# A change to a kernel

A Trainium2 kernel in raw Bass. Each change is traced through the code before it is run; then its result is given, and at the end why.

## The inputs

From the reference program:

~~~python
kernel_name = 'mk_decoder_preln_d1_seqx_r8_e9bd60'
~~~

The reference program's inputs, by name, type and shape:

~~~text
x: float32 [16, 56, 512]
ctx_4096: float32 [16, 1500, 512]
L0_attn_wq: float32 [512, 512]
L0_attn_wk: float32 [512, 128]
L0_attn_wv: float32 [512, 128]
L0_attn_wo: float32 [512, 512]
L0_xattn_Wq_d: float32 [512, 64]
L0_xattn_W_qk: float32 [64, 512]
L0_xattn_Wkv_d: float32 [512, 32]
L0_xattn_Wv_u: float32 [32, 512]
L0_ffn_gate: float32 [8, 16]
L0_ffn_kernel: float32 [512, 512]
L0_ffn_bias: float32 [512]
L0_ffn_lora_A: float32 [16, 32, 512]
L0_ffn_lora_B: float32 [16, 512, 32]
L0_ffn_lora_A_shared: float32 [32, 512]
L0_ffn_lora_B_shared: float32 [512, 32]
~~~

## The kernel

This version passes the check below. Parts that the changes do not touch are left out, as marked.

~~~python
from contextlib import ExitStack
import concourse.bass as bass
from concourse import mybir
F32 = mybir.dt.float32
F32R = mybir.dt.float32r
ALU = mybir.AluOpType
ACT = mybir.ActivationFunctionType
AX = mybir.AxisListType
B, S, D = 16, 56, 512
PAIRS = B // 2
SLOT = 64
CH = D // 128
G, R, HD = 8, 4, 16
H, L = 16, 32
LQ = D // 8
NK = 1500
KT = NK // 4
KC = 125
KG = KT // KC
HN = H * S
HALF = HN // 2
ROWT = HN // 128
KP = NK // 3
PIECES = ROWT * 3
RANK, NL = 32, 16
EPS = 1e-5
NEG = -1e30
PR = 8
STB = 2
MXB = 3
GROUPS = 2 * KG
ADDS = 4 * KG - 1
LOOP_BODIES = 2
FIRST_LOOPED, LAST_LOOPED = 1, 6
IDENT_MADE, MASKS_MADE, PADS_MADE, ALL_MADE = 2, 6, 10, 12
PIECES_IN = [3, 2, 4, 3, 0, 0, 0, 3, 4, 1, 3, 0]
STEPS = [
    [("Ah", "a"), ("M", 2), ("L0", "n"), ("M", 1), ("A", "a"), ("AS", "a"), ("N0", "n")],
    [("CT", "a"), ("M", 1), ("T1", "n")],
    [("K", "n"), ("M", 1), ("Qh", "n"), ("M", 3), ("Q1", "n")],
    [("M", 1), ("S0", "n"), ("S1", "n"), ("S2", "n"), ("S3", "n"), ("SM0", "n"), ("NM", "m"), ("SM1", "n")],
    [("SE0", "n"), ("Ah", "b"), ("MT", "m"), ("A", "b"), ("SE1", "n"), ("V", "n"), ("SN0", "n")],
# ... lines 43 to 50 left out
BANK = {"Ah": (1, 0), "A": (1, 0), "CT": (1, 0), "MT": (0, 1), "T1": 1, "K": 1, "Qh": 0, "Q1": 0,
# ... lines 52 to 54 left out
def steps_of(i, g):
    done = sum(PIECES_IN[g // GROUPS * GROUPS:g + 1])
    done += sum(w for h in range(g // GROUPS * GROUPS, g) for name, w in STEPS[h] if name == "M")
    for name, w in STEPS[g]:
        if name == "M":
            if 2 * i + g // GROUPS < B:
                yield name, range(done, done + w)
            done += w
            continue
        n = {"n": i + 1, "f": i - 1, "a": 2 * i + 1, "b": 2 * i + 2, "m": 2 * i, "o": 2 * i + 1}[w]
        if 0 <= n < (PAIRS if w in "nf" else B):
            yield name, n
def pieces_within(g):
    done = sum(PIECES_IN[g // GROUPS * GROUPS:g])
    done += sum(w for h in range(g // GROUPS * GROUPS, g) for name, w in STEPS[h] if name == "M")
    return range(done, done + PIECES_IN[g])
def decoder_layer(nc, x, ctx_t, wq, wk, wv, wo, wq_d, w_qk, wkv_d, wv_u, gate_t, kern, bias,
                  lora_a, lora_b, lora_as, lora_bs, out):
    with ExitStack() as stack:
        rates = {}
        def sb(name, shape, dt=F32):
            return stack.enter_context(nc.sbuf_tensor(name, shape, dt))
        def bank(name):
            return stack.enter_context(nc.psum_tensor(name, [128, 512], F32))
        def sem(name, per_pair):
            s = stack.enter_context(nc.semaphore(name))
            rates[s.name] = per_pair * LOOP_BODIES
            return s
        ctx_sb = sb("ctx_sb", [128, 2, CH, NK])
        wq_sb = sb("wq_sb", [128, CH, D])
        wk_sb = sb("wk_sb", [128, CH, 128])
# ... lines 86 to 96 left out
        q_st = sb("q_st", [98, 2, 2, HN], F32R)
        q_hl = sb("q_hl", [128, 2, 2, HN // 4], F32R)
        p_ring = sb("p_ring", [KC, PR, HALF])
        acc = sb("acc", [KC, 2, H, 128])
# ... lines 101 to 103 left out
        x_sb = sb("x_sb", [128, 2, D])
# ... lines 105 to 111 left out
        vhat = sb("vhat", [128, 2, G // 2, 2 * HD])
# ... lines 113 to 127 left out
        ident = sb("ident", [128, 128])
        ones = sb("ones", [128, L])
        gmask = sb("gmask", [128, G])
        e8 = sb("e8", [128, 8])
        cmask = sb("cmask", [128, S])
        minus_half = sb("minus_half", [128, 1])
        eps_col = sb("eps_col", [128, 1])
        g8 = sb("g8", [128, PAIRS])
        gkron = sb("gkron", [128, PAIRS, 8])
        spare = ctx_sb[:, 1, :, :].rearrange("p c k -> p (c k)")
        lora_raw = [spare[:, 0:2048], spare[:, 2048:4096]]
        lora_eff = [p_ring[0:64, :, :].rearrange("p a b -> p (a b)"),
                    acc[0:64, :, :, :].rearrange("p a h s -> p (a h s)")]
        st_ps = [bank(f"st_ps{n}") for n in range(STB)]
        mx_ps = [bank(f"mx_ps{n}") for n in range(MXB)]
        pv_ps = bank("pv_ps")
        mi_ps = [bank(f"mi_ps{n}") for n in range(2)]
        a_eff = nc.dram_tensor("a_eff", [PAIRS, D, RANK], F32).ap()
        b_eff = nc.dram_tensor("b_eff", [PAIRS, RANK, D], F32).ap()
        x_in = [sem(f"x_in{n}", 16) for n in range(2)]
        ctx_in = [sem(f"ctx_in{n}", 16) for n in range(2)]
        ab_in = sem("ab_in", 32)
        for s in x_in + ctx_in:
            rates[s.name] = 32
        w_attn = sem("w_attn", 0)
        w_out = sem("w_out", 0)
        w_latent = sem("w_latent", 0)
        w_cross = sem("w_cross", 0)
        w_ffn = sem("w_ffn", 0)
        raw_in = sem("raw_in", 0)
        eff_out = sem("eff_out", 0)
# ... lines 159 to 162 left out
        q_in = [sem(f"q_in{n}", 0) for n in range(2)]
        for s in q_in:
            rates[s.name] = 16 * 12
        y_out = sem("y_out", 32)
        pool_c = sem("pool_c", 0)
        dve_c = sem("dve_c", 0)
        lora_ps = sem("lora_ps", 0)
        lora_sb = sem("lora_sb", 0)
        ln = [sem("ln0", 3), sem("ln1", 4), sem("ln2", 5)]
        ln_eps = [sem(f"ln_eps{n}", 1) for n in range(3)]
        x3_base = sem("x3_base", 1)
        ln_pow = [sem(f"ln_pow{n}", 1) for n in range(3)]
        st_done = sem("st_done", 48)
# ... lines 176 to 199 left out
        qh_hi = sem("qh_hi", 1)
        qh_lo = sem("qh_lo", 1)
# ... lines 202 to 209 left out
        t3_sb = sem("t3_sb", 1)
        f1_sb = sem("f1_sb", 1)
        f2_sb = sem("f2_sb", 1)
        def step_bank(name, n):
            b = BANK[name]
            return mi_ps[b[n % 2] if isinstance(b, tuple) else b]
        def lora_bank(q):
            return [*st_ps, *mx_ps, pv_ps][q % 6]
        block = stack.enter_context(nc.Block())
        def counter(at):
            def due(s, count):
                assert count > 0
                return count if at[0] is None else at[0] * rates[s.name] + count
            return due
        def run_bodies(eng, at, body):
            body(0)
            with eng.Fori(0, (LAST_LOOPED - FIRST_LOOPED + 1) // LOOP_BODIES) as rnd:
                at[0] = rnd
                for i in range(FIRST_LOOPED, FIRST_LOOPED + LOOP_BODIES):
                    body(i)
                at[0] = None
            for i in range(LAST_LOOPED + 1, PAIRS + 1):
                body(i)
        @block.sync
        def _(sp):
            at = [None]
            due = counter(at)
            dma = sp.dma_start
            def pair_index(n):
                return n if at[0] is None else at[0] * LOOP_BODIES + n
            def batch_index(b):
                return b if at[0] is None else at[0] * (2 * LOOP_BODIES) + b
            def load_x(n):
                if n >= 2:
                    sp.wait_ge(ln[1], due(ln[1], 4 * (n - 2) + 1))
                for h in range(2):
                    dma(x_sb[h * SLOT:h * SLOT + S, n % 2, :], x[pair_index(n), h]).then_inc(x_in[n % 2], 16)
            def load_ctx(b):
                if b >= 2:
                    sp.wait_ge(ps["A"], due(ps["A"], b - 1))
                dma(ctx_sb[:, b % 2, :, :],
                    ctx_t[batch_index(b)].rearrange("(p c) k -> p c k", c=CH)).then_inc(ctx_in[b % 2], 16)
            def load_ab(n):
                dma(a_sb[:, :, 0:RANK],
                    a_eff[pair_index(n)].rearrange("(c p) r -> p c r", p=128)).then_inc(ab_in, 16)
                dma(b_sb[0:RANK, :], b_eff[pair_index(n)]).then_inc(ab_in, 16)
            def spread_ct(b):
                for part, dst in ((0, 0), (1, L), (0, 2 * L)):
                    if dst == 0:
                        sp.wait_ge(a_hi, due(a_hi, b + 1))
                    if dst == L:
                        sp.wait_ge(a_lo, due(a_lo, b + 1))
                    for t in range(4):
                        dma(c_st[dst:dst + L, b % 4, t * KT:(t + 1) * KT].bitcast(F32),
                            ct_hl[t * L:(t + 1) * L, part, :].bitcast(F32)).then_inc(cst_in[b % 4], 16)
            def spread_q(n):
                for part, dst in ((0, 0), (0, L), (1, 2 * L)):
                    if dst == 0:
                        sp.wait_ge(qh_hi, due(qh_hi, n + 1))
                    if part == 1:
                        sp.wait_ge(qh_lo, due(qh_lo, n + 1))
                    for t in range(4):
                        dma(q_st[dst:dst + L, n % 2, :, t * 4 * S:(t + 1) * 4 * S].bitcast(F32),
                            q_hl[t * L:(t + 1) * L, part, :, :].bitcast(F32)).then_inc(q_in[n % 2], 16)
            def spread_m(b):
                sp.wait_ge(mt_sb, due(mt_sb, b + 1))
                for part in range(2):
                    dma(q_st[96 + part:97 + part, b // 2 % 2, b % 2, :].bitcast(F32)
                        .rearrange("a (j p) -> a j p", p=128),
                        m_t[part * ROWT:(part + 1) * ROWT, :]).then_inc(m_in[b % 2], 16)
            def store_y(n):
                sp.wait_ge(f2_sb, due(f2_sb, n + 1))
                for h in range(2):
                    dma(out[pair_index(n), h], x3n[h * SLOT:h * SLOT + S, :]).then_inc(y_out, 16)
            sp.wait_ge(dve_c, due(dve_c, 1))
            load_x(0)
            for c in range(2):
                dma(wq_sb[:, 2 * c:2 * c + 2, :], wq[c * 256:(c + 1) * 256, :].rearrange("(c p) n -> p c n", p=128))\
                    .then_inc(w_attn, 16)
            dma(wk_sb[:, :, :], wk.rearrange("(c p) n -> p c n", p=128)).then_inc(w_attn, 16)
            dma(wv_sb[:, :, :], wv.rearrange("(c p) n -> p c n", p=128)).then_inc(w_attn, 16)
            dma(wkv_sb[:, :, :], wkv_d.rearrange("(p c) n -> p c n", c=CH)).then_inc(w_latent, 16)
            for k in range(2):
                dma(lora_raw[k], (lora_a, lora_b)[k].rearrange("n (e f) r -> (n e) (f r)", e=8)).then_inc(raw_in, 16)
            dma(g8[:, :], gate_t).then_inc(raw_in, 16)
            load_ctx(0)
            dma(wo_sb[:, :, :], wo.rearrange("(r p) n -> p r n", p=128)).then_inc(w_out, 16)
            dma(wqd_sb[:, :, :], wq_d.rearrange("(c p) n -> p c n", p=128)).then_inc(w_cross, 16)
            for half in range(2):
                dma(wqk_sb[half * LQ:(half + 1) * LQ, :], w_qk).then_inc(w_cross, 16)
            for t in range(4):
                dma(wvu_sb[t * L:(t + 1) * L, :], wv_u).then_inc(w_cross, 16)
            spread_ct(0)
            sp.wait_ge(lora_ps, due(lora_ps, 8))
            load_ctx(1)
            dma(kern_sb[:, :, :], kern.rearrange("(c p) n -> p c n", p=128)).then_inc(w_ffn, 16)
            sp.wait_ge(pool_c, due(pool_c, PADS_MADE))
            dma(a_sb[:, :, RANK:2 * RANK], lora_as.rearrange("(c p) r -> p c r", p=128)).then_inc(w_ffn, 16)
            dma(b_sb[RANK:2 * RANK, :], lora_bs).then_inc(w_ffn, 16)
            dma(b_sb[2 * RANK:2 * RANK + 1, :], bias).then_inc(y_out, 16)
            sp.wait_ge(eff_out, due(eff_out, 32))
            spread_q(0)
            def body(i):
                if 2 * i + 2 < B:
                    load_x(i + 1)
                    load_ctx(2 * i + 2)
                for g in range(2 * GROUPS):
                    for name, n in steps_of(i, g):
                        if name == "A":
                            spread_ct(n)
                            if n % 2 and n + 2 < B:
                                load_ctx(n + 2)
                        elif name == "MT":
                            spread_m(n)
                        elif name == "Y":
                            load_ab(n)
                        elif name == "H":
                            spread_q(n)
                        elif name == "F2":
                            store_y(n)
            run_bodies(sp, at, body)
            sp.wait_ge(y_out, due(y_out, 32 * PAIRS + 16))
        @block.tensor
        def _(pe):
            at = [None]
            due = counter(at)
            mm = pe.matmul
            def four_transposes(bank_, src):
                for c in range(4):
                    last = pe.transpose(bank_[:, c * 128:(c + 1) * 128], src[:, c * 128:(c + 1) * 128], ident[:, :])
                return last
            def queries(o, heads):
                for r in heads:
                    for c in range(CH):
                        last = mm(o[:, r * 128:(r + 1) * 128], wq_sb[:, c, r * 128:(r + 1) * 128],
                                  xnt[:, c, :], start=(c == 0), stop=(c == CH - 1))
                return last
            def latents(o, slot, chunks):
                for c in chunks:
                    for t in range(4):
                        last = mm(o[t * L:(t + 1) * L, 0:KT], wkv_sb[:, c, :],
                                  ctx_sb[:, slot, c, t * KT:(t + 1) * KT], start=(c == 0), stop=(c == CH - 1))
                return last
            def step(name, n, i=0, g=0):
                if name == "M":
                    for p in n:
# ... lines 356 to 434 left out
                elif name == "Ah":
                    if n % 2 == 0 and n:
                        pe.wait_ge(s1_sb, due(s1_sb, 2 * n + 3))
                    pe.wait_ge(ctx_in[slot], due(ctx_in[slot], 16 * (n // 2 + 1)))
                    latents(o, slot, (0, 1))
                    return
# ... lines 441 to 446 left out
                elif name == "MT":
# ... lines 448 to 451 left out
                    if n % 2 and n + 1 < B:
                        pe.wait_ge(qh_lo, due(qh_lo, n // 2 + 2))
                    pe.wait_ge(nm_step, due(nm_step, 3 * n + 3))
                    last = pe.transpose(o[0:2 * ROWT, 0:128],
# ... lines 456 to 499 left out
            def scores(b, g, t):
                unit = b * 24 + g * 4 + t
                half, k = g // KG, g % KG
                if g == 0 and t == 0:
                    pe.wait_ge(m_in[b % 2], due(m_in[b % 2], 32 * (b // 2 + 1)))
                if unit >= STB:
                    pe.wait_ge(exp_done, due(exp_done, unit - STB + 1))
                mm(st_ps[unit % STB][0:KC, 0:HALF], c_st[:, b % 4, t * KT + k * KC:t * KT + (k + 1) * KC],
                   q_st[:, b // 2 % 2, b % 2, half * HALF:(half + 1) * HALF],
                   start=True, stop=True).then_inc(st_done, 1)
            def sums(b, g):
                half, k = g // KG, g % KG
                pe.wait_ge(exp_done, due(exp_done, b * 24 + g * 4 + 4))
                if g == 0:
                    pe.wait_ge(ct_sb, due(ct_sb, b + 1))
                if k == 0 and b * 2 + half:
                    pe.wait_ge(ox_sb, due(ox_sb, b * 2 + half))
                for t in range(4):
                    unit = b * 24 + g * 4 + t
                    last = mm(pv_ps[t * L:(t + 1) * L, 0:HALF], c_nat[:, b % 4, k, t * L:(t + 1) * L],
                              p_ring[:, unit % PR, :], start=(k == 0), stop=(k == KG - 1))
                last.then_inc(pv_done, 1)
            def maxima(b, p):
                j, k = p // 3, p % 3
                if p == 0:
                    pe.wait_ge(cst_in[b % 4], due(cst_in[b % 4], 16 * 12 * (b // 4 + 1)))
                    pe.wait_ge(q_in[b // 2 % 2], due(q_in[b // 2 % 2], 16 * 12 * (b // 4 + 1)))
                if b * PIECES + p >= MXB:
                    pe.wait_ge(red_done, due(red_done, b * PIECES + p - MXB + 1))
                mm(mx_ps[(b * PIECES + p) % MXB][:, 0:KP], q_st[0:96, b // 2 % 2, b % 2, j * 128:(j + 1) * 128],
                   c_st[0:96, b % 4, k * KP:(k + 1) * KP], start=True, stop=True).then_inc(mx_done, 1)
            def lora_factors(since, until):
                pe.wait_ge(raw_in, due(raw_in, 16 * 3))
                pe.wait_ge(dve_c, due(dve_c, 4))
                for q in range(since, until):
                    if q >= 6:
                        pe.wait_ge(lora_sb, due(lora_sb, q - 5))
                    mm(lora_bank(q)[0:64, :], gkron[:, :, :].rearrange("p i e -> p (i e)"),
                       lora_raw[q // 4][:, q % 4 * 512:(q % 4 + 1) * 512], start=True, stop=True)\
                        .then_inc(lora_ps, 1)
            pe.wait_ge(pool_c, due(pool_c, IDENT_MADE))
            step("T1", 0)
            pe.wait_ge(w_attn, due(w_attn, 16 * 4))
            for name in ("K", "Qh", "Q1", "S0", "S1", "S2", "S3"):
                step(name, 0)
            pe.wait_ge(s1_sb, due(s1_sb, 4))
            pe.wait_ge(w_latent, due(w_latent, 16))
            for name in ("Ah", "A", "V", "CT"):
                step(name, 0)
            lora_factors(0, 6)
            for name in ("P0", "P1", "P2", "P3", "O1"):
                step(name, 0)
            lora_factors(6, 8)
            pe.wait_ge(w_out, due(w_out, 16))
            step("Wh", 0)
            step("W1", 0)
            step("T2", 0)
            pe.wait_ge(w_cross, due(w_cross, 16 * 7))
            pe.wait_ge(pool_c, due(pool_c, PADS_MADE))
            for name in ("CQ", "H"):
                step(name, 0)
            pe.wait_ge(w_ffn, due(w_ffn, 16 * 3))
            pe.wait_ge(y_out, due(y_out, 16))
            pe.wait_ge(lora_sb, due(lora_sb, 8))
            pe.wait_ge(pool_c, due(pool_c, ALL_MADE))
            def body(i):
                for g in range(2 * GROUPS):
                    part, gg = g // GROUPS, g % GROUPS
                    bs, bm = 2 * i - 1 + part, 2 * i + part
                    todo = pieces_within(g) if bm < B else []
                    bl, gl = (bs, gg - 1) if gg else (bs - 1, GROUPS - 1)
                    for t in range(4):
                        if 0 <= bs < B:
                            scores(bs, gg, t)
                        for p in todo[t:t + 1]:
                            maxima(bm, p)
                        if t == 1 and 0 <= bl < B:
                            sums(bl, gl)
                    for name, n in steps_of(i, g):
                        step(name, n, i, g)
            run_bodies(pe, at, body)
        @block.scalar
        def _(act):
            at = [None]
            due = counter(at)
            def copy(dst, src, scale=1.0):
                return act.activation(dst, src, ACT.Copy, scale=scale)
            def step(name, n, i=0, g=0):
                if name == "XC":
                    act.wait_ge(ln[1], due(ln[1], 4 * n + 4))
                    if n + 2 >= PAIRS:
                        act.wait_ge(f2_sb, due(f2_sb, n))
                    copy(x3[:, :], x2_sb[:, n % 2, :]).then_inc(x3_base, 1)
                    return
# ... lines 594 to 596 left out
                if name in ("SE0", "SE1"):
                    k = int(name[2])
                    rows = p1[:, k * 2 * G:(k + 1) * 2 * G, 0:S]
                    act.wait_ge(soft, due(soft, 4 * n + 2 * k + 2))
                    act.activation(rows, rows, ACT.Exp).then_inc(soft_e, 1)
                    return
                o = step_bank(name, n)
                act.wait_ge(ps[name], due(ps[name], n + 1))
                if name == "T1":
                    copy(xnt[:, :, :].rearrange("p c s -> p (c s)"), o[:, :]).then_inc(t1_sb, 1)
# ... lines 607 to 624 left out
                elif name == "H":
                    if n >= 2:
                        act.wait_ge(st_done, due(st_done, 24 * (2 * n - 2)))
                    if n:
                        act.wait_ge(q_in[(n - 1) % 2], due(q_in[(n - 1) % 2], 16 * 12 * ((n - 1) // 2 + 1)))
                    copy(q_hl[:, 0, :, :].rearrange("p b (j s) -> p b j s", s=S),
                         o[:, 0:448].rearrange("p (j b s) -> p b j s", j=4, b=2)).then_inc(qh_hi, 1)
                elif name == "A":
                    if n:
                        act.wait_ge(a_lo, due(a_lo, n))
                    copy(ct_f[:, :], o[:, 0:KT]).then_inc(a_f, 1)
                elif name == "CT":
                    copy(c_nat[:, n % 4, :, :].rearrange("p k l -> p (k l)"), o[0:KC, 0:KG * 128])\
                        .then_inc(ct_sb, 1)
                elif name == "MT":
                    if n:
                        act.wait_ge(m_in[(n - 1) % 2], due(m_in[(n - 1) % 2], 32 * ((n - 1) // 2 + 1)))
                    copy(m_t[:, :], o[0:2 * ROWT, 0:128]).then_inc(mt_sb, 1)
                elif name == "Y":
# ... lines 644 to 647 left out
                elif name == "T3":
                    copy(xnt[:, :, :].rearrange("p c s -> p (c s)"), o[:, :]).then_inc(t3_sb, 1)
                elif name == "F1":
                    copy(ax_t[0:2 * RANK, :], o[0:2 * RANK, 0:128]).then_inc(f1_sb, 1)
            def exponentials(b, g):
                half = g // KG
                for t in range(4):
                    unit = b * 24 + g * 4 + t
                    act.wait_ge(st_done, due(st_done, unit + 1))
                    old = unit - PR
                    if old >= 0:
                        act.wait_ge(pv_done, due(pv_done, old // 4 + 1))
                        act.wait_ge(acc_done, due(acc_done, old // 12 * ADDS + max(old % 12, 1)))
                    act.activation(p_ring[:, unit % PR, :], st_ps[unit % STB][0:KC, 0:HALF], ACT.Exp,
                                   scale=float(L) ** -0.5).then_inc(exp_done, 1)
            def out_of_sums(b, half):
                act.wait_ge(pv_done, due(pv_done, b * 6 + half * KG + KG))
                if b % 2 == 0 and half == 0 and b:
                    act.wait_ge(ps["Y"], due(ps["Y"], b // 2))
                copy(ox[:, half * 8:half * 8 + 8, b % 2, :],
                     pv_ps[:, 0:HALF].rearrange("p (h s) -> p h s", h=8)).then_inc(ox_sb, 1)
            act.wait_ge(dve_c, due(dve_c, 2))
            def lora_out(since, until):
                for q in range(since, until):
                    act.wait_ge(lora_ps, due(lora_ps, q + 1))
                    copy(lora_eff[q // 4][:, q % 4 * 512:(q % 4 + 1) * 512], lora_bank(q)[0:64, :])\
                        .then_inc(lora_sb, 1)
            for name in ("T1", "Q1", "SE0", "SE1", "A", "V", "CT"):
                step(name, 0)
            lora_out(0, 6)
            for name in ("P0", "P1", "P2", "P3", "O1"):
                step(name, 0)
            lora_out(6, 8)
            act.wait_ge(lora_sb, due(lora_sb, 8))
            for k, dst in enumerate((a_eff, b_eff)):
                act.dma_start(dst.rearrange("i (e f) r -> (i e) (f r)", e=8), lora_eff[k][:, 0:2048])\
                    .then_inc(eff_out, 16)
            for name in ("T2", "CQ", "H"):
                step(name, 0)
            act.wait_ge(eff_out, due(eff_out, 32))
            def body(i):
                for g in range(2 * GROUPS):
                    part, gg = g // GROUPS, g % GROUPS
                    bs = 2 * i - 1 + part
                    if 0 <= bs < B:
                        exponentials(bs, gg)
                    bl, gl = (bs, gg - 1) if gg else (bs - 1, GROUPS - 1)
                    if 0 <= bl < B and gl % KG == KG - 1:
                        out_of_sums(bl, gl // KG)
                    for name, n in steps_of(i, g):
                        step(name, n, i, g)
            run_bodies(act, at, body)
        @block.vector
        def _(ve):
            at = [None]
            due = counter(at)
            def statistics(which, n, src):
                s = ln[which]
                k = (3 * n, 4 * n + 1, 5 * n + 2)[which]
                ve.bn_stats(stats[:, which, 0:6], src).then_inc(s, 1)
                ve.wait_ge(s, due(s, k + 1))
                ve.tensor_copy(stats[:, which, 6:7], eps_col[:, :])
                ve.bn_aggr(mv[:, which, :], stats[:, which, 0:6]).then_inc(s, 1)
            def normalise(which, n, src, dst):
                ve.wait_ge(ln_pow[which], due(ln_pow[which], n + 1))
                ve.tensor_scalar(dst, src, mv[:, which, 0:1], rstd[:, which, 1:2], ALU.subtract, ALU.mult)\
                    .then_inc(ln[which], 1)
            def step(name, n, i=0, g=0):
                if name == "M":
                    for p in n:
                        reduce_piece(2 * i + g // GROUPS, p)
                    return
                slot = n % 2
                if name == "L0":
                    ve.wait_ge(x_in[slot], due(x_in[slot], 32 * (n // 2 + 1)))
                    statistics(0, n, x_sb[:, slot, :])
                elif name == "N0":
                    normalise(0, n, x_sb[:, slot, :], xn[:, :])
                elif name == "N1":
                    normalise(1, n, x2_sb[:, slot, :], xn[:, :])
                elif name == "N2":
# ... lines 729 to 748 left out
                if name == "K":
                    for b in range(2):
                        k = o[:, b * SLOT:b * SLOT + S].unsqueeze(1).to_broadcast([128, G, S])
                        ve.tensor_tensor(khat[:, b, :, :], k, gmask[:, :].unsqueeze(2).to_broadcast([128, G, S]),
                                         ALU.mult).then_inc(k_sb, 1)
                elif name in ("S0", "S1", "S2", "S3"):
                    r = int(name[1])
# ... lines 756 to 758 left out
                elif name == "W1":
                    if n >= 2:
                        ve.wait_ge(x3_base, due(x3_base, n - 1))
                    ve.tensor_tensor(x2_sb[:, slot, :], o[:, :], x_sb[:, slot, :], ALU.add).then_inc(ln[1], 1)
                    ve.wait_ge(ln[1], due(ln[1], 4 * n + 1))
                    statistics(1, n, x2_sb[:, slot, :])
                elif name == "H":
                    ve.wait_ge(qh_hi, due(qh_hi, n + 1))
                    hi = q_hl[:, 0, :, :].rearrange("p b (j s) -> p b j s", s=S)
                    lo = q_hl[:, 1, :, :].rearrange("p b (j s) -> p b j s", s=S)
                    ve.tensor_tensor(lo, o[:, 0:448].rearrange("p (j b s) -> p b j s", j=4, b=2), hi.bitcast(F32),
                                     ALU.subtract).then_inc(qh_lo, 1)
                elif name == "DT":
                    ve.reciprocal(r_den[:, :], o[:, 0:H * L:L]).then_inc(r_sb, 1)
                elif name == "YT":
                    ve.wait_ge(y_out, due(y_out, 32 * n + 16))
                    ve.wait_ge(r_sb, due(r_sb, n + 1))
                    ve.tensor_tensor(x3n[:, :].rearrange("p (h d) -> p h d", d=L),
                                     o[:, :].rearrange("p (h d) -> p h d", d=L),
                                     r_den[:, :].unsqueeze(2).to_broadcast([128, H, L]), ALU.mult).then_inc(ln[2], 1)
                    ve.wait_ge(ln[2], due(ln[2], 5 * n + 1))
                    ve.wait_ge(x3_base, due(x3_base, n + 1))
# ... lines 781 to 785 left out
            def softmax(n, k):
                rows = p1[:, k * 2 * G:(k + 1) * 2 * G, 0:S]
                most = sm[:, 0, k * 2 * G:(k + 1) * 2 * G]
                ve.wait_ge(s1_sb, due(s1_sb, 4 * n + 2 * k + 2))
                ve.tensor_reduce(most, rows, AX.X, ALU.max).then_inc(soft, 1)
                ve.wait_ge(soft, due(soft, 4 * n + 2 * k + 1))
                ve.tensor_tensor(rows, rows, most.unsqueeze(2).to_broadcast([128, 2 * G, S]), ALU.subtract)\
                    .then_inc(soft, 1)
            def softmax_end(n, k):
                rows = p1[:, k * 2 * G:(k + 1) * 2 * G, 0:S]
                total, inverse = (sm[:, j, k * 2 * G:(k + 1) * 2 * G] for j in (1, 2))
                ve.wait_ge(soft_e, due(soft_e, 2 * n + k + 1))
                ve.tensor_reduce(total, rows, AX.X, ALU.add).then_inc(soft_n, 1)
                ve.wait_ge(soft_n, due(soft_n, 6 * n + 3 * k + 1))
                ve.reciprocal(inverse, total).then_inc(soft_n, 1)
                ve.wait_ge(soft_n, due(soft_n, 6 * n + 3 * k + 2))
                ve.tensor_tensor(rows, rows, inverse.unsqueeze(2).to_broadcast([128, 2 * G, S]), ALU.mult)\
                    .then_inc(soft_n, 1)
# ... lines 804 to 818 left out
            def reduce_piece(b, p):
                unit = b * PIECES + p
                ve.wait_ge(mx_done, due(mx_done, unit + 1))
                ve.tensor_reduce(mx_p[:, p:p + 1], mx_ps[unit % MXB][:, 0:KP], AX.X, ALU.max).then_inc(red_done, 1)
            def negated_maxima(b):
                ve.wait_ge(red_done, due(red_done, (b + 1) * PIECES))
                ve.tensor_reduce(nm[:, :], mx_p[:, :].rearrange("p (j k) -> p j k", k=3), AX.X, ALU.max, negate=True)\
                    .then_inc(nm_step, 1)
                ve.wait_ge(nm_step, due(nm_step, 3 * b + 1))
                if b:
                    ve.wait_ge(ps["MT"], due(ps["MT"], b))
                ve.tensor_copy(nm_hl[:, 0, :], nm[:, :]).then_inc(nm_step, 1)
                ve.wait_ge(nm_step, due(nm_step, 3 * b + 2))
                ve.tensor_tensor(nm_hl[:, 1, :], nm[:, :], nm_hl[:, 0, :].bitcast(F32), ALU.subtract)\
                    .then_inc(nm_step, 1)
            ve.memset(x_sb[:, :, :], 0.0).then_inc(dve_c, 1)
            ve.memset(vhat[:, :, :, :], 0.0)
            ve.memset(eps_col[:, :], EPS)
            ve.memset(minus_half[:, :], -0.5).then_inc(dve_c, 1)
            step("L0", 0)
            step("N0", 0)
            ve.wait_ge(pool_c, due(pool_c, IDENT_MADE))
            ve.tensor_reduce(gmask[:, :], ident[:, :].rearrange("p (g d) -> p g d", d=HD), AX.X, ALU.add)
            ve.tensor_reduce(e8[:, :], ident[:, :].rearrange("p (a e) -> p e a", e=8), AX.X, ALU.add)\
                .then_inc(dve_c, 1)
            ve.wait_ge(dve_c, due(dve_c, 3))
            step("K", 0)
            ve.wait_ge(pool_c, due(pool_c, MASKS_MADE))
            for name in ("S0", "S1", "S2", "S3"):
                step(name, 0)
            ve.wait_ge(raw_in, due(raw_in, 16 * 3))
            ve.tensor_tensor(gkron[:, :, :], g8[:, :].unsqueeze(2).to_broadcast([128, PAIRS, 8]),
                             e8[:, :].unsqueeze(1).to_broadcast([128, PAIRS, 8]), ALU.mult).then_inc(dve_c, 1)
            for name in ("SM0", "SM1", "SN0", "SN1", "AS"):
                step(name, 0)
            for name in ("W1", "N1", "H"):
                step(name, 0)
            def body(i):
                if i == PAIRS:
                    add_up_last()
                for g in range(2 * GROUPS):
                    part, gg = g // GROUPS, g % GROUPS
                    bm = 2 * i + part
                    if bm < B:
                        for p in pieces_within(g):
                            reduce_piece(bm, p)
                    for name, n in steps_of(i, g):
                        step(name, n, i, g)
            run_bodies(ve, at, body)
        @block.gpsimd
        def _(po):
            at = [None]
            due = counter(at)
            def add_up(b, half, since=1, until=ADDS):
                if 0 <= b < B:
                    base = (b * 2 + half) * ADDS
                    dst = acc[:, b // 2 % 2, half * 8:(half + 1) * 8, b % 2 * SLOT:b % 2 * SLOT + S]
                for k in range(since, until + 1):
                    if 0 <= b < B:
                        unit = (b * 2 + half) * 12 + k
                        po.wait_ge(exp_done, due(exp_done, unit + 1))
                        if k == 1:
                            first = p_ring[:, (unit - 1) % PR, :].rearrange("p (h s) -> p h s", s=S)
                        else:
                            po.wait_ge(acc_done, due(acc_done, base + k - 1))
                            first = dst
                        po.tensor_tensor(dst, first, p_ring[:, unit % PR, :].rearrange("p (h s) -> p h s", s=S),
                                         ALU.add).then_inc(acc_done, 1)
            def power(which, n):
                if not 0 <= n < PAIRS:
                    return
                po.wait_ge(ln[which], due(ln[which], (3 * n + 2, 4 * n + 3, 5 * n + 4)[which]))
                po.tensor_tensor(rstd[:, which, 0:1], mv[:, which, 1:2], eps_col[:, :], ALU.add)\
                    .then_inc(ln_eps[which], 1)
                po.wait_ge(ln_eps[which], due(ln_eps[which], n + 1))
                po.tensor_tensor(rstd[:, which, 1:2], rstd[:, which, 0:1], minus_half[:, :], ALU.pow)\
                    .then_inc(ln_pow[which], 1)
            made = [0]
            def make(instruction):
                made[0] += 1
                instruction.then_inc(pool_c, 1)
                po.wait_ge(pool_c, due(pool_c, made[0]))
            make(po.memset(ident[:, :], 0.0))
            make(po.affine_select(out=ident[:, :], in_=ident[:, :], compare_op=ALU.not_equal, fill=1.0,
                                  base=0, pattern=[[-1, 128]], channel_multiplier=1))
            assert made[0] == IDENT_MADE
            po.wait_ge(dve_c, due(dve_c, 2))
            power(0, 0)
            make(po.memset(cmask[:, :], 0.0))
            for h in range(2):
                half_mask = cmask[h * SLOT:(h + 1) * SLOT, :]
                make(po.affine_select(out=half_mask, in_=half_mask, compare_op=ALU.is_ge, fill=NEG, base=0,
                                      pattern=[[-1, S]], channel_multiplier=1))
            make(po.memset(p1[:, :, S:SLOT], 0.0))
            assert made[0] == MASKS_MADE
            make(po.memset(ones[:, :], 1.0))
            make(po.memset(y_t[:, :, :], 0.0))
            make(po.memset(ax_t[64:96, :], 1.0))
            make(po.memset(b_sb[64:96, :], 0.0))
            assert made[0] == PADS_MADE
            make(po.memset(c_st[96:98, :, :].bitcast(F32), 1.0))
            power(1, 0)
            po.wait_ge(eff_out, due(eff_out, 32))
            make(po.memset(acc[:, :, :, :], 1.0))
            assert made[0] == ALL_MADE
            def body(i):
                power(0, i + 1)
                if i < PAIRS:
                    for half in range(2):
                        add_up(2 * i - 1, half)
                add_up(2 * i, 0)
                power(1, i + 1)
                add_up(2 * i, 1, until=3)
                power(2, i - 1)
                add_up(2 * i, 1, since=4)
            run_bodies(po, at, body)
def kernel(**inputs):
    import numpy as np
    import concourse.bacc as bacc
    from concourse.bass_utils import run_bass_kernel_spmd
    a = {k: np.asarray(v) for k, v in inputs.items()}
    arrays = {
        "x": a["x"].reshape(PAIRS, 2, S, D),
        "ctx_t": a["ctx_4096"].transpose(0, 2, 1),
        "wq": a["L0_attn_wq"].reshape(D, G, R, HD).transpose(0, 2, 1, 3).reshape(D, D),
        "wk": a["L0_attn_wk"],
        "wv": a["L0_attn_wv"],
        "wo": a["L0_attn_wo"].reshape(G, R, HD, D).transpose(1, 0, 2, 3).reshape(D, D),
        "wq_d": a["L0_xattn_Wq_d"],
# ... lines 948 to 960 left out
    for name, value in arrays.items():
        value = np.ascontiguousarray(value)
        feed[f"in_{name}"] = value
        ins[name] = nc.dram_tensor(f"in_{name}", value.shape, mybir.dt.from_np(value.dtype), kind="ExternalInput").ap()
    out = nc.dram_tensor("out_y", (PAIRS, 2, S, D), F32, kind="ExternalOutput").ap()
# ... lines 966 to 969 left out
~~~

## The check

Each version is built for the chip and then run in the instruction-level simulator with its race detector on. The run must end, and the outputs must be finite and agree with the reference within bounds. A version can fail by a data race, a semaphore race, a deadlock, NaN or inf, wrong values, a read of memory that it has not written, or a refusal by the build. The simulator fills memory that was never written with NaN and refuses most reads of bytes that still belong to an earlier tile. The race detector takes semaphore waits and drains, with what follows from them, as order. Queue order serves between TensorE's matmuls and transposes, except in the row-tile case below; on another engine it does not order a compute instruction's write after an earlier compute instruction's read, whatever the distance. It also counts as data races, when nothing orders them, two engines on one PSUM bank and 32-partition quadrant, reads included; two matmuls from different row tiles of one tiling mode into one bank and quadrant; and two Pool instructions in which different Q7 cores both read or both write the same 16 partitions, the cores being counted from each operand's start partition. A wait on an engine's compute instruction covers its earlier compute instructions. Most reads of SBUF or PSUM bytes last written under another tensor's name are refused, padding included.

## Change 1, to the kernel above

~~~diff
--- before.py
+++ after.py
@@ -32,7 +32,7 @@
 ADDS = 4 * KG - 1
 LOOP_BODIES = 2
 FIRST_LOOPED, LAST_LOOPED = 1, 6
-IDENT_MADE, MASKS_MADE, PADS_MADE, ALL_MADE = 2, 6, 10, 12
+IDENT_MADE, MASKS_MADE, PADS_MADE, CST_MADE, ALL_MADE = 2, 6, 10, 11, 12
 PIECES_IN = [3, 2, 4, 3, 0, 0, 0, 3, 4, 1, 3, 0]
 STEPS = [
     [("Ah", "a"), ("M", 2), ("L0", "n"), ("M", 1), ("A", "a"), ("AS", "a"), ("N0", "n")],
@@ -131,6 +131,7 @@
         e8 = sb("e8", [128, 8])
         cmask = sb("cmask", [128, S])
         minus_half = sb("minus_half", [128, 1])
+        table = sb("table", [128, 1])
         eps_col = sb("eps_col", [128, 1])
         g8 = sb("g8", [128, PAIRS])
         gkron = sb("gkron", [128, PAIRS, 8])
@@ -147,7 +148,9 @@
         x_in = [sem(f"x_in{n}", 16) for n in range(2)]
         ctx_in = [sem(f"ctx_in{n}", 16) for n in range(2)]
         ab_in = sem("ab_in", 32)
-        for s in x_in + ctx_in:
+        for s in x_in:
+            rates[s.name] = 16
+        for s in ctx_in:
             rates[s.name] = 32
         w_attn = sem("w_attn", 0)
         w_out = sem("w_out", 0)
@@ -166,6 +169,7 @@
         y_out = sem("y_out", 32)
         pool_c = sem("pool_c", 0)
         dve_c = sem("dve_c", 0)
+        gk_done = sem("gk_done", 0)
         lora_ps = sem("lora_ps", 0)
         lora_sb = sem("lora_sb", 0)
         ln = [sem("ln0", 3), sem("ln1", 4), sem("ln2", 5)]
@@ -213,6 +217,9 @@
         def step_bank(name, n):
             b = BANK[name]
             return mi_ps[b[n % 2] if isinstance(b, tuple) else b]
+        def spread_first_q(dma, part, dst, t):
+            dma(q_st[dst:dst + L, 0, :, t * 4 * S:(t + 1) * 4 * S].bitcast(F32),
+                q_hl[t * L:(t + 1) * L, part, :, :].bitcast(F32)).then_inc(q_in[0], 16)
         def lora_bank(q):
             return [*st_ps, *mx_ps, pv_ps][q % 6]
         block = stack.enter_context(nc.Block())
@@ -242,8 +249,7 @@
             def load_x(n):
                 if n >= 2:
                     sp.wait_ge(ln[1], due(ln[1], 4 * (n - 2) + 1))
-                for h in range(2):
-                    dma(x_sb[h * SLOT:h * SLOT + S, n % 2, :], x[pair_index(n), h]).then_inc(x_in[n % 2], 16)
+                dma(x_sb[:, n % 2, :], x[pair_index(n)].rearrange("b s d -> (b s) d")).then_inc(x_in[n % 2], 16)
             def load_ctx(b):
                 if b >= 2:
                     sp.wait_ge(ps["A"], due(ps["A"], b - 1))
@@ -281,19 +287,19 @@
                 sp.wait_ge(f2_sb, due(f2_sb, n + 1))
                 for h in range(2):
                     dma(out[pair_index(n), h], x3n[h * SLOT:h * SLOT + S, :]).then_inc(y_out, 16)
-            sp.wait_ge(dve_c, due(dve_c, 1))
             load_x(0)
+            dma(wk_sb[:, :, :], wk.rearrange("(c p) n -> p c n", p=128)).then_inc(w_attn, 16)
             for c in range(2):
                 dma(wq_sb[:, 2 * c:2 * c + 2, :], wq[c * 256:(c + 1) * 256, :].rearrange("(c p) n -> p c n", p=128))\
                     .then_inc(w_attn, 16)
-            dma(wk_sb[:, :, :], wk.rearrange("(c p) n -> p c n", p=128)).then_inc(w_attn, 16)
             dma(wv_sb[:, :, :], wv.rearrange("(c p) n -> p c n", p=128)).then_inc(w_attn, 16)
             dma(wkv_sb[:, :, :], wkv_d.rearrange("(p c) n -> p c n", c=CH)).then_inc(w_latent, 16)
+            load_ctx(0)
+            dma(g8[:, :], gate_t).then_inc(raw_in, 16)
             for k in range(2):
                 dma(lora_raw[k], (lora_a, lora_b)[k].rearrange("n (e f) r -> (n e) (f r)", e=8)).then_inc(raw_in, 16)
-            dma(g8[:, :], gate_t).then_inc(raw_in, 16)
-            load_ctx(0)
             dma(wo_sb[:, :, :], wo.rearrange("(r p) n -> p r n", p=128)).then_inc(w_out, 16)
+            load_x(1)
             dma(wqd_sb[:, :, :], wq_d.rearrange("(c p) n -> p c n", p=128)).then_inc(w_cross, 16)
             for half in range(2):
                 dma(wqk_sb[half * LQ:(half + 1) * LQ, :], w_qk).then_inc(w_cross, 16)
@@ -302,16 +308,20 @@
             spread_ct(0)
             sp.wait_ge(lora_ps, due(lora_ps, 8))
             load_ctx(1)
+            sp.wait_ge(qh_hi, due(qh_hi, 1))
+            for t in range(4):
+                spread_first_q(dma, 0, 0, t)
+            for t in range(2):
+                spread_first_q(dma, 0, L, t)
             dma(kern_sb[:, :, :], kern.rearrange("(c p) n -> p c n", p=128)).then_inc(w_ffn, 16)
             sp.wait_ge(pool_c, due(pool_c, PADS_MADE))
             dma(a_sb[:, :, RANK:2 * RANK], lora_as.rearrange("(c p) r -> p c r", p=128)).then_inc(w_ffn, 16)
             dma(b_sb[RANK:2 * RANK, :], lora_bs).then_inc(w_ffn, 16)
             dma(b_sb[2 * RANK:2 * RANK + 1, :], bias).then_inc(y_out, 16)
-            sp.wait_ge(eff_out, due(eff_out, 32))
-            spread_q(0)
             def body(i):
                 if 2 * i + 2 < B:
-                    load_x(i + 1)
+                    if i:
+                        load_x(i + 1)
                     load_ctx(2 * i + 2)
                 for g in range(2 * GROUPS):
                     for name, n in steps_of(i, g):
@@ -327,6 +337,8 @@
                             spread_q(n)
                         elif name == "F2":
                             store_y(n)
+                if i == 0:
+                    sp.wait_ge(eff_out, due(eff_out, 32))
             run_bodies(sp, at, body)
             sp.wait_ge(y_out, due(y_out, 32 * PAIRS + 16))
         @block.tensor
@@ -529,8 +541,7 @@
                 mm(mx_ps[(b * PIECES + p) % MXB][:, 0:KP], q_st[0:96, b // 2 % 2, b % 2, j * 128:(j + 1) * 128],
                    c_st[0:96, b % 4, k * KP:(k + 1) * KP], start=True, stop=True).then_inc(mx_done, 1)
             def lora_factors(since, until):
-                pe.wait_ge(raw_in, due(raw_in, 16 * 3))
-                pe.wait_ge(dve_c, due(dve_c, 4))
+                pe.wait_ge(gk_done, due(gk_done, 1))
                 for q in range(since, until):
                     if q >= 6:
                         pe.wait_ge(lora_sb, due(lora_sb, q - 5))
@@ -538,30 +549,32 @@
                        lora_raw[q // 4][:, q % 4 * 512:(q % 4 + 1) * 512], start=True, stop=True)\
                         .then_inc(lora_ps, 1)
             pe.wait_ge(pool_c, due(pool_c, IDENT_MADE))
+            for _ in range(16):
+                mm(mx_ps[0][:, 0:128], ident[:, :], ident[:, :], start=True, stop=True)
             step("T1", 0)
             pe.wait_ge(w_attn, due(w_attn, 16 * 4))
             for name in ("K", "Qh", "Q1", "S0", "S1", "S2", "S3"):
                 step(name, 0)
             pe.wait_ge(s1_sb, due(s1_sb, 4))
             pe.wait_ge(w_latent, due(w_latent, 16))
-            for name in ("Ah", "A", "V", "CT"):
+            for name in ("Ah", "A", "V", "CT", "P0", "P1"):
                 step(name, 0)
-            lora_factors(0, 6)
-            for name in ("P0", "P1", "P2", "P3", "O1"):
+            lora_factors(0, 2)
+            for name in ("P2", "P3", "O1"):
                 step(name, 0)
-            lora_factors(6, 8)
+            lora_factors(2, 3)
             pe.wait_ge(w_out, due(w_out, 16))
             step("Wh", 0)
             step("W1", 0)
+            lora_factors(3, 7)
             step("T2", 0)
+            lora_factors(7, 8)
             pe.wait_ge(w_cross, due(w_cross, 16 * 7))
             pe.wait_ge(pool_c, due(pool_c, PADS_MADE))
             for name in ("CQ", "H"):
                 step(name, 0)
-            pe.wait_ge(w_ffn, due(w_ffn, 16 * 3))
-            pe.wait_ge(y_out, due(y_out, 16))
             pe.wait_ge(lora_sb, due(lora_sb, 8))
-            pe.wait_ge(pool_c, due(pool_c, ALL_MADE))
+            pe.wait_ge(pool_c, due(pool_c, CST_MADE))
             def body(i):
                 for g in range(2 * GROUPS):
                     part, gg = g // GROUPS, g % GROUPS
@@ -577,6 +590,9 @@
                             sums(bl, gl)
                     for name, n in steps_of(i, g):
                         step(name, n, i, g)
+                if i == 0:
+                    pe.wait_ge(w_ffn, due(w_ffn, 16 * 3))
+                    pe.wait_ge(y_out, due(y_out, 16))
             run_bodies(pe, at, body)
         @block.scalar
         def _(act):
@@ -651,6 +667,8 @@
                     copy(ax_t[0:2 * RANK, :], o[0:2 * RANK, 0:128]).then_inc(f1_sb, 1)
             def exponentials(b, g):
                 half = g // KG
+                if b == 0 and g == 0:
+                    act.wait_ge(eff_out, due(eff_out, 32))
                 for t in range(4):
                     unit = b * 24 + g * 4 + t
                     act.wait_ge(st_done, due(st_done, unit + 1))
@@ -666,25 +684,36 @@
                     act.wait_ge(ps["Y"], due(ps["Y"], b // 2))
                 copy(ox[:, half * 8:half * 8 + 8, b % 2, :],
                      pv_ps[:, 0:HALF].rearrange("p (h s) -> p h s", h=8)).then_inc(ox_sb, 1)
-            act.wait_ge(dve_c, due(dve_c, 2))
+            act.wait_ge(dve_c, due(dve_c, 1))
+            act.activation(table[:, :], minus_half[:, :], ACT.Exp)
             def lora_out(since, until):
                 for q in range(since, until):
                     act.wait_ge(lora_ps, due(lora_ps, q + 1))
                     copy(lora_eff[q // 4][:, q % 4 * 512:(q % 4 + 1) * 512], lora_bank(q)[0:64, :])\
                         .then_inc(lora_sb, 1)
-            for name in ("T1", "Q1", "SE0", "SE1", "A", "V", "CT"):
+            for name in ("T1", "Q1", "SE0", "A", "SE1"):
                 step(name, 0)
-            lora_out(0, 6)
-            for name in ("P0", "P1", "P2", "P3", "O1"):
+            act.wait_ge(dve_c, due(dve_c, 2))
+            for name in ("V", "CT", "P0", "P1"):
                 step(name, 0)
-            lora_out(6, 8)
+            lora_out(0, 2)
+            for name in ("P2", "P3", "O1"):
+                step(name, 0)
+            lora_out(2, 7)
+            step("T2", 0)
+            lora_out(7, 8)
+            for name in ("CQ", "H"):
+                step(name, 0)
+            act.wait_ge(qh_hi, due(qh_hi, 1))
+            for t in range(2, 4):
+                spread_first_q(act.dma_start, 0, L, t)
+            act.wait_ge(qh_lo, due(qh_lo, 1))
+            for t in range(4):
+                spread_first_q(act.dma_start, 1, 2 * L, t)
             act.wait_ge(lora_sb, due(lora_sb, 8))
             for k, dst in enumerate((a_eff, b_eff)):
                 act.dma_start(dst.rearrange("i (e f) r -> (i e) (f r)", e=8), lora_eff[k][:, 0:2048])\
                     .then_inc(eff_out, 16)
-            for name in ("T2", "CQ", "H"):
-                step(name, 0)
-            act.wait_ge(eff_out, due(eff_out, 32))
             def body(i):
                 for g in range(2 * GROUPS):
                     part, gg = g // GROUPS, g % GROUPS
@@ -719,7 +748,7 @@
                     return
                 slot = n % 2
                 if name == "L0":
-                    ve.wait_ge(x_in[slot], due(x_in[slot], 32 * (n // 2 + 1)))
+                    ve.wait_ge(x_in[slot], due(x_in[slot], 16 * (n // 2 + 1)))
                     statistics(0, n, x_sb[:, slot, :])
                 elif name == "N0":
                     normalise(0, n, x_sb[:, slot, :], xn[:, :])
@@ -831,10 +860,9 @@
                 ve.wait_ge(nm_step, due(nm_step, 3 * b + 2))
                 ve.tensor_tensor(nm_hl[:, 1, :], nm[:, :], nm_hl[:, 0, :].bitcast(F32), ALU.subtract)\
                     .then_inc(nm_step, 1)
-            ve.memset(x_sb[:, :, :], 0.0).then_inc(dve_c, 1)
-            ve.memset(vhat[:, :, :, :], 0.0)
             ve.memset(eps_col[:, :], EPS)
             ve.memset(minus_half[:, :], -0.5).then_inc(dve_c, 1)
+            ve.memset(vhat[:, :, :, :], 0.0).then_inc(dve_c, 1)
             step("L0", 0)
             step("N0", 0)
             ve.wait_ge(pool_c, due(pool_c, IDENT_MADE))
@@ -844,12 +872,7 @@
             ve.wait_ge(dve_c, due(dve_c, 3))
             step("K", 0)
             ve.wait_ge(pool_c, due(pool_c, MASKS_MADE))
-            for name in ("S0", "S1", "S2", "S3"):
-                step(name, 0)
-            ve.wait_ge(raw_in, due(raw_in, 16 * 3))
-            ve.tensor_tensor(gkron[:, :, :], g8[:, :].unsqueeze(2).to_broadcast([128, PAIRS, 8]),
-                             e8[:, :].unsqueeze(1).to_broadcast([128, PAIRS, 8]), ALU.mult).then_inc(dve_c, 1)
-            for name in ("SM0", "SM1", "SN0", "SN1", "AS"):
+            for name in ("S0", "S1", "SM0", "S2", "S3", "SM1", "SN0", "SN1", "AS"):
                 step(name, 0)
             for name in ("W1", "N1", "H"):
                 step(name, 0)
@@ -902,8 +925,6 @@
             make(po.affine_select(out=ident[:, :], in_=ident[:, :], compare_op=ALU.not_equal, fill=1.0,
                                   base=0, pattern=[[-1, 128]], channel_multiplier=1))
             assert made[0] == IDENT_MADE
-            po.wait_ge(dve_c, due(dve_c, 2))
-            power(0, 0)
             make(po.memset(cmask[:, :], 0.0))
             for h in range(2):
                 half_mask = cmask[h * SLOT:(h + 1) * SLOT, :]
@@ -911,18 +932,26 @@
                                       pattern=[[-1, S]], channel_multiplier=1))
             make(po.memset(p1[:, :, S:SLOT], 0.0))
             assert made[0] == MASKS_MADE
+            po.wait_ge(dve_c, due(dve_c, 1))
+            power(0, 0)
             make(po.memset(ones[:, :], 1.0))
             make(po.memset(y_t[:, :, :], 0.0))
             make(po.memset(ax_t[64:96, :], 1.0))
             make(po.memset(b_sb[64:96, :], 0.0))
             assert made[0] == PADS_MADE
             make(po.memset(c_st[96:98, :, :].bitcast(F32), 1.0))
+            assert made[0] == CST_MADE
+            po.wait_ge(raw_in, due(raw_in, 16 * 3))
+            po.wait_ge(dve_c, due(dve_c, 3))
+            po.tensor_tensor(gkron[:, :, :], g8[:, :].unsqueeze(2).to_broadcast([128, PAIRS, 8]),
+                             e8[:, :].unsqueeze(1).to_broadcast([128, PAIRS, 8]), ALU.mult).then_inc(gk_done, 1)
             power(1, 0)
-            po.wait_ge(eff_out, due(eff_out, 32))
-            make(po.memset(acc[:, :, :, :], 1.0))
-            assert made[0] == ALL_MADE
             def body(i):
                 power(0, i + 1)
+                if i == 0:
+                    po.wait_ge(eff_out, due(eff_out, 32))
+                    make(po.memset(acc[:, :, :, :], 1.0))
+                    assert made[0] == ALL_MADE
                 if i < PAIRS:
                     for half in range(2):
                         add_up(2 * i - 1, half)
@@ -938,7 +967,7 @@
     from concourse.bass_utils import run_bass_kernel_spmd
     a = {k: np.asarray(v) for k, v in inputs.items()}
     arrays = {
-        "x": a["x"].reshape(PAIRS, 2, S, D),
+        "x": np.pad(a["x"].reshape(PAIRS, 2, S, D), ((0, 0), (0, 0), (0, SLOT - S), (0, 0))),
         "ctx_t": a["ctx_4096"].transpose(0, 2, 1),
         "wq": a["L0_attn_wq"].reshape(D, G, R, HD).transpose(0, 2, 1, 3).reshape(D, D),
         "wk": a["L0_attn_wk"],
~~~

### Trace

1. Hunks in order.
- `CST_MADE` = 11 names an existing pool_c count.
- New `table` [128,1]; x_in rates go from 32 to 16; new semaphore `gk_done`; new helper `spread_first_q`.
- `load_x` becomes one 128-partition DMA. SP drops `dve_c >= 1`; loads of wk, ctx 0, g8 and x 1 move earlier.
- SP spreads six of the first twelve q pieces, and its eff_out wait goes to the end of `body(0)`.
- PE: gk_done replaces raw_in and dve_c; 16 warm-up matmuls go into `mx_ps[0]`; LoRA factors are split 2/1/4/1; w_ffn and y_out waits go to the end of `body(0)`; ALL_MADE becomes CST_MADE.
- ACT: Exp into `table`, new prologue order, six q DMAs, and the eff_out wait inside `exponentials(0,0)`.
- DVE: x_sb memset and gkron removed, dve_c renumbered, softmax interleaved.
- Pool: power(0,0) later, gkron added, acc memset moved into `body(0)`. Host pads x.

2. Is the padded load complete? x becomes (8,2,64,512); `x[pair].rearrange("b s d -> (b s) d")` is [128,512] and fills `x_sb[:, n % 2, :]`. Rows 56-63 and 120-127 receive the host's zeros, which the memset used to supply. With the memset gone, SP's removed wait has nothing to order.

3. x_in counts. n=0 gives slot 0 the value 16, and L0 waits 16*(0//2+1)=16. n=1 gives slot 1 the value 16 from the prologue. In the loop, i=1 handles n=2 (wait 32) and i=2 handles n=3 (wait 32); each round adds 16 to each slot, matching the rate. n=7 waits 64 on slot 1, after four loads. `if i:` skips only the load of n=1 already issued. load_x(2) still waits ln[1] >= 1, posted by W1 of n=0, the residual reader of slot 0; that instruction comes after N0, which it follows through the chain W1 depends on. Slot 1 has no earlier reader.

4. dve_c: minus_half gives 1, vhat 2, e8 3. Pool's `dve_c >= 1` covers the earlier eps_col memset, so power(0,0) reads written constants. ACT waits 1 before reading minus_half for `table`, which nobody reads. ACT writes vhat only in V, after `dve_c >= 2`. DVE reads eps_col in `statistics` after its wait on bn_stats' increment, which covers the earlier memsets. Pool reads e8 after `dve_c >= 3`. Every use has its count.

5. Does Pool's new order stall? Masks need nothing outside Pool. power(0,0) needs ln[0]=2, from DVE's L0, which needs only x 0; DVE's N0 then gets ln_pow. The gkron wait for dve_c 3 follows N0 and IDENT on DVE. raw_in 48 comes from three DMAs that SP issues without waiting. gkron precedes power(1,0), so PE's lora_factors(0,2) is not waiting behind W1. No cycle appears.

6. gkron on Pool: two SBUF fp32 inputs with broadcasts and an SBUF output, all starting at partition 0, so legal there. The preceding memset at partition 96 is closed by `make`'s wait, as are those at 64. Unwaited neighbours after gkron (power(1,0), power(0,1), acc memset) start at partition 0, so each core keeps its own partitions.

7. PE no longer waits raw_in. gk_done is posted by gkron after Pool's `raw_in >= 48`, so the lora_raw and g8 writes are ordered before the matmuls transitively. The reverse hazard, load_ctx(1) over the same bytes, still has `lora_ps >= 8`.

8. LoRA banks: q 0..7 use st0, st1, mx0, mx1, mx2, pv, st0, st1. q=6 waits lora_sb 1, q=7 waits 2. Warm-up matmuls hit mx0 with no reader; q=2 follows on TensorE's queue, and both are full-array, so no row-tile conflict exists. ident is complete by IDENT_MADE. Before the body, lora_sb 8 frees all banks.

9. ACT against PE for deadlock. PE: P0, P1, q0-1, P2, P3, O1, q2, Wh, W1, q3-6, T2, q7, CQ, H. ACT: P0, P1, q0-1, P2, P3, O1, q2-6, T2, q7, CQ, H. While ACT waits on q3, PE needs Wh and W1; printed W1 evacuation belongs to DVE, and O1 was already copied. SP issued w_out and w_cross before waiting lora_ps 8. T2 needs N1 and so power(1,0), which is reachable. The sequences match.

10. Is moving A before SE1 safe on ACT? SE0 waits soft=2 from SM0, while SE1 waits soft=4 from SM1. A depends on PE after `s1_sb >= 4`, which DVE reaches with S3, without needing SE1. SN1 waits soft_e=2 afterwards. DVE's order S0, S1, SM0, S2, S3 works: SM0 waits s1_sb 2 and touches p1 rows 0..15 of its second axis, while the second softmax half touches 16..31. The printed soft counts remain 1,2 then 3,4. The S steps' writes are partly left out and are not guessed.

11. First q spread: SP issues part 0 to rows 0 (t=0..3) and 32 (t=0,1), ACT row 32 (t=2,3) and part 1 to row 64 (t=0..3). That is 6+6 DMAs, 192 in total, and maxima waits 16*12=192. Can mixed queues meet a wait early? No: 192 needs all twelve, and spread_q(2) follows qh_hi 3, whose H waits st_done 48, reached only after `q_in[0]` was used. The hi reads follow qh_hi 1, the lo reads qh_lo 1. H of n=1 waits q_in[0] 192 before overwriting q_hl, and DVE's lo write follows that qh_hi. Shapes are [32,2,224] on both sides.

12. eff_out moved. lora_eff[0] lies in p_ring: its first new writer is exponentials(0,0) at i=0, part 1, after `eff_out >= 32`. In the loop bs starts at 1, so the test never fires with a register count. lora_eff[1] lies in acc: Pool waits 32 before the memset, and add_up(0,0) follows that memset's wait. Its count is 12, matching ALL_MADE. PE's dropped ALL_MADE leaves acc's readers; the step lines are left out, but acc sums for batch 0 start after the memset, so an acc_done wait carries it.

13. load_ab reads a_eff on Y. Batch 1's scores run at i=1, so pair 0's Y cannot belong to i=0; SP's wait at the end of `body(0)` precedes it. The same holds for kern, a_sb, b_sb and PE's late w_ffn/y_out waits. y_out=16 is only the bias DMA there, since store_y(0) needs PE's later work. SP's kern load waits on qh_hi 1 and PADS only, neither depending on body(0).

14. Does Pool stall in body(0)? power(0,1) needs ln[0]=5 from L0 of n=1, whose x was loaded in the prologue. eff_out then comes from ACT's prologue. exponentials do not need the memset until unit 8, when acc_done is required, and Pool reaches it.

15. No fault found. The riskiest changes are the early reuse of p_ring and acc, closed by ACT's and Pool's `eff_out >= 32`, and the transitive raw_in order, closed by gk_done. Remaining doubt lies in unprinted step waits and tiny SBUF growth. The forecast is a pass.

Verdict before the run: it passes the check (chance of passing: 85 in 100).

### Result

The version passed the check. It also gave the right result on a Trainium2 chip.

## Why change 1 passed

A near version deadlocked:

~~~text
DeadlockException: Deadlock detected!
simulate(): machine quiescent with 10 timeline(s) still parked — deadlock:
  Core 0: DVE waits for SP, SP waits for DVE.
  The program has branches, so an instruction said to be still to come may never run.
  Core 0: DVE is stuck at I-4525 (BNStats, kernel.py:734): x_in0 (Sem100) is 48 and must be >= 64. SP I-170 (DMACopy, kernel.py:250) adds 16 on each pass of its loop, and SP is stuck in that loop at I-184.
  Core 0: SP is stuck at I-184 (DMACopy, kernel.py:267): a_hi (Sem186) is 7 and must be >= 8. DVE I-4547 (TensorCopy, kernel.py:761) adds 1 on each pass of its loop, and DVE is stuck in that loop at I-4525; 4 more instructions would add to it.
[cut]
~~~

From that version to this one:

~~~diff
--- before.py
+++ after.py
@@ -149,4 +149,6 @@
         ctx_in = [sem(f"ctx_in{n}", 16) for n in range(2)]
         ab_in = sem("ab_in", 32)
+        for s in x_in:
+            rates[s.name] = 16
         for s in ctx_in:
             rates[s.name] = 32
~~~

The place where the near version broke was the semaphore arithmetic of `x_in` after `load_x` shrank from two DMAs to one. In the looped bodies, `due` returns `at[0] * rates[s.name] + count`. Each round loads two pairs, one per slot, so each `x_in` semaphore gains 16 per round.

`sem(f"x_in{n}", 16)` multiplies by `LOOP_BODIES` and records 32. The lines `for s in x_in:` / `rates[s.name] = 16` correct that, and L0's count `16 * (n // 2 + 1)` fits the single DMA.

The near version lacks those two lines, so the rate stays 32. In the first round (n=2), L0 waits 0*32+32=32 and 32 is present. In the second round (the same body, real n=4) it waits 32+32=64, while loads 0, 2 and 4 have given 48. The message says exactly this: `x_in0 (Sem100) is 48 and must be >= 64`.

DVE parks at BNStats. SP then parks in `spread_ct`, needing `a_hi` 8 (b=7) from the stalled DVE, so it never reaches a further load. The rule comes from the code: the rate must equal the increments of one round. With 16, the second round waits 16+32=48, which is met.

The trace in hindsight. The forecast was right. Step 3 decided it: it checked that each round adds 16 to each slot and matches the rate, the point on which the near version deadlocked.

Step 13 is false in "kern load waits on qh_hi 1 and PADS only": the kern DMA stands before SP's PADS wait, and earlier SP waits such as `lora_ps` 8 precede it. Its conclusion, that nothing there depends on `body(0)`, still holds. Step 8's "both are full-array" is false for q=2: `gkron` gives 64 columns, written to `lora_bank(q)[0:64, :]`. Both matmuls contract over all 128 partitions, so its conclusion of no row-tile conflict stands.

Step 12's "an acc_done wait carries it" rests on left-out PE lines; step 10's S writes are left out too. The pass settles both for the check, and the clean deadlock-free run settles the orders of steps 5, 9 and 14.

To carry over. When a change alters how many DMAs feed a semaphore inside a hardware loop, recount both the wait's constant and the per-round rate, and test the second round, since the first multiplies the rate by zero.
